# A change to a kernel

A Trainium2 kernel in raw Bass for eight cores. Each change is traced through the code before it is run; then its result is given, and at the end why.

## The inputs

From the reference program:

~~~python
kernel_name = 'mk_conv_seq_d1_conv_nchw512_aa349c'
_drawn_inputs = setup_inputs
def setup_inputs(seed: int = 0):
    np.random.seed(seed)
    _w = jnp.asarray
    def _rec_inputs():
        import jax
        import jax.numpy as jnp
        _gk = jax.random.key(seed)
        x = -0.000125 + 0.9999 * jax.random.normal(jax.random.fold_in(_gk, 1), (4, 512, 128, 128), jnp.float32)
        return x
    x = _rec_inputs()
    def _L0_conv_setup():
        import jax, jax.numpy as jnp
        import numpy as np
        DIM = 512
        NB = 8
        BS = DIM // NB
        MODES = (64, 33)
        LAM = 0.01
        B, H, W = (4, 128, 128)
        def _complex_linear(zr, zi, wr, wi, br, bi):
            yr = jnp.einsum('bhwni,nij->bhwnj', zr, wr) - jnp.einsum('bhwni,nij->bhwnj', zi, wi) + br
            yi = jnp.einsum('bhwni,nij->bhwnj', zr, wi) + jnp.einsum('bhwni,nij->bhwnj', zi, wr) + bi
            return (yr, yi)
        def _softshrink(y, lam):
            return jnp.sign(y) * jnp.maximum(jnp.abs(y) - lam, 0.0)
        key = jax.random.key(seed)
        ks = jax.random.split(key, 10)
        f32 = jnp.float32
        return {'x': jax.random.normal(ks[0], (B, DIM, H, W), dtype=f32), 'w1_real': jax.random.normal(ks[1], (NB, BS, BS), dtype=f32) * 0.02, 'w1_imag': jax.random.normal(ks[2], (NB, BS, BS), dtype=f32) * 0.02, 'b1_real': jax.random.normal(ks[3], (NB, BS), dtype=f32) * 0.02, 'b1_imag': jax.random.normal(ks[4], (NB, BS), dtype=f32) * 0.02, 'w2_real': jax.random.normal(ks[5], (NB, BS, BS), dtype=f32) * 0.02, 'w2_imag': jax.random.normal(ks[6], (NB, BS, BS), dtype=f32) * 0.02, 'b2_real': jax.random.normal(ks[7], (NB, BS), dtype=f32) * 0.02, 'b2_imag': jax.random.normal(ks[8], (NB, BS), dtype=f32) * 0.02, 'fuse_w': jax.random.normal(ks[9], (DIM, DIM), dtype=f32) * 0.02}
    _L0_conv_all = _L0_conv_setup()
    _L0_conv_in = {k: v for k, v in _L0_conv_all.items() if k in ('w1_real', 'w1_imag', 'b1_real', 'b1_imag', 'w2_real', 'w2_imag', 'b2_real', 'b2_imag', 'fuse_w', )}
    del _L0_conv_all
    return {
        "x": x,
        "L0_conv_w1_real": _L0_conv_in["w1_real"],
        "L0_conv_w1_imag": _L0_conv_in["w1_imag"],
        "L0_conv_b1_real": _L0_conv_in["b1_real"],
        "L0_conv_b1_imag": _L0_conv_in["b1_imag"],
        "L0_conv_w2_real": _L0_conv_in["w2_real"],
        "L0_conv_w2_imag": _L0_conv_in["w2_imag"],
        "L0_conv_b2_real": _L0_conv_in["b2_real"],
        "L0_conv_b2_imag": _L0_conv_in["b2_imag"],
        "L0_conv_fuse_w": _L0_conv_in["fuse_w"],
    }
def setup_inputs(seed=0):
    import zlib
    import numpy as np
    out = dict(_drawn_inputs(seed))
    spreads = {}
    factors = {'L0_conv_w1_real': 8.0,
     'L0_conv_w1_imag': 8.0,
     'L0_conv_b1_real': 8.0,
     'L0_conv_b1_imag': 8.0,
     'L0_conv_w2_real': 8.0,
     'L0_conv_w2_imag': 8.0,
     'L0_conv_b2_real': 8.0,
     'L0_conv_b2_imag': 8.0}
    for name, (base, spread) in spreads.items():
        noise = np.random.default_rng([zlib.crc32(name.encode()), seed]).standard_normal(out[name].shape)
        drawn = base * np.exp(spread * noise) if base else spread * noise
        out[name] = jnp.asarray(drawn.astype(out[name].dtype))
    for name, factor in factors.items():
        out[name] = (out[name] * factor).astype(out[name].dtype)
    return out
~~~

## The kernel

This version passes the check below.

~~~python
from contextlib import ExitStack
import concourse.bass as bass
from concourse import mybir
B, C, H, W = 4, 512, 128, 128
NB, BS = 8, 64
KH, KW = 64, 33
LAM = 0.01
P = 128
CORES = 8
CB = C // P
HO = H * B // CORES
R2 = 2 * KW
SN = R2
NCONST = 2 * R2 + 2 * KH + 3 * P
FOLDS = 4
FIRST = CB - 1
XC = 16
XB = 4
X_CHUNKS = P // XC
S1_C = 8
S1_JOBS = P // S1_C
S2_JOBS = (KW + 7) // 8
LN = 352
L_JOBS = KH * KW // LN
T_JOBS = 5
KN = KW - 1
I1_KW = 4
I1_JOBS = KN // (2 * I1_KW)
EB = 4
MLP_ORDER = (("s2", 0), ("s2", 1), ("l1", 0), ("s2", 2), ("l1", 1), ("l2", 0), ("s2", 3),
             ("l1", 2), ("s2", 4), ("l2", 1), ("l1", 3), ("l2", 2), ("l1", 4), ("l2", 3), ("l1", 5),
             ("t", 0), ("t", 1), ("l2", 4), ("l2", 5))
S1_PAIR_BEFORE = (("s2", 0), ("l1", 1), ("l1", 2), ("l1", 3), ("l1", 4), ("l1", 5))
FIRST_ORDER = (("s1", 2), ("row", 0), ("s1", 6), ("s2", 0), ("s1", 2), ("s2", 1), ("s1", 2), ("l1", 0), ("s2", 2), ("l1", 1), ("l2", 0), ("s1", 2),
               ("l1", 2), ("l2", 1), ("l2", 2), ("s1", 2), ("t", 0), ("row", 1), ("next", 2), ("s2", 3), ("s2", 4), ("next", 2), ("l1", 3), ("s2", 5),
               ("next", 2), ("l1", 4), ("l2", 3), ("next", 2), ("l1", 5), ("l2", 4), ("next", 2), ("l2", 5), ("t", 1), ("next", 2))
I2_BEFORE = (("s2", 1), ("s2", 2), ("s2", 3))
ETB = 3
TH = 4
TP = TH * W
TILES = HO // TH
L_PAIRS = 3
def mlp_parts(cb, j):
    return [(j // L_PAIRS, 2 * (j % L_PAIRS) + i) if cb == 0 else (i, j) for i in range(2)]
def mlp_input(cb, j):
    return j if cb == 0 else ((j + 1) * LN - 1) // KH // 8
def results(cb, j):
    if cb == 0:
        return L_PAIRS * (j % 2) + j // 2 + 2 if j < T_JOBS - 1 else L_JOBS
    return -(-min(16 * (j // 2 + 1), KW) * KH // LN)
def s2_count(cb, j):
    return cb * S2_JOBS + (cb > 0) + j + 1
AHEAD = [(0, k) for k in range(FIRST)] + [(1, 0), (1, 1), (0, CB - 1), (1, 2), (1, CB - 1)]
PIECES = AHEAD + [(m, k) for m in range(TILES) for k in range(CB) if (m, k) not in AHEAD]
TURN = {piece: n for n, piece in enumerate(PIECES)}
def forward_jobs():
    last = CB - 1
    jobs = []
    first_s1 = iter([("s1", j, 0) for j in range(S1_JOBS)])
    def last_rows_back(cb):
        return [("i1", 3, cb), ("i0", 0, cb)]
    for cb in range(CB):
        next_s1 = iter([("s1", j, cb + 1) for j in range(S1_JOBS)] if cb < last else [])
        def some_s1(n=1):
            return [job for _, job in zip(range(n), next_s1)]
        for stage, j in FIRST_ORDER if cb == 0 else MLP_ORDER:
            if cb == 0:
                if stage == "s1":
                    jobs += [job for _, job in zip(range(j), first_s1)]
                elif stage == "next":
                    jobs += some_s1(j)
                else:
                    jobs.append((stage, j, cb))
                continue
            if cb == last and (stage, j) in I2_BEFORE:
                jobs.append(("i2", I2_BEFORE.index((stage, j)), cb))
            if (stage, j) in S1_PAIR_BEFORE:
                jobs += some_s1(2)
            jobs.append((stage, j, cb))
            if cb == last and (stage, j) == ("s2", 0):
                jobs += last_rows_back(cb - 1)
        if cb < last:
            jobs += some_s1(2)
            jobs += [("i1", 0, cb), ("i1", 1, cb), ("t", 2, cb), ("t", 3, cb), ("t", 4, cb)]
            jobs += some_s1(S1_JOBS) + [("i1", 2, cb)] + (last_rows_back(cb) if cb < last - 1 else [])
        else:
            jobs += [("i1", 0, cb), ("i1", 1, cb), ("t", 2, cb), ("t", 3, cb), ("mix", 0, cb), ("t", 4, cb), ("i1", 2, cb), ("i1", 3, cb)]
            jobs += [("mix_next", 0, cb), ("i0", 0, cb), ("i2", FIRST, cb), ("i2", FIRST + 1, cb), ("mix", 1, cb), ("i2", FIRST + 2, cb)]
            jobs += [("mix_next", 1, cb)] + [("i2", j, cb) for j in range(FIRST + 3, len(AHEAD))]
    return jobs
def slots():
    free, slot_of, before, user = [0, 1, 2, 3], [], [], {}
    for n, (stage, j, cb) in enumerate(JOBS):
        if stage == "mix_next":
            slot_of.append(None)
            before.append(None)
            continue
        slot = free.pop(0)
        if stage != "mix":
            free.append(slot)
        slot_of.append(slot)
        before.append(user.get(slot))
        user[slot] = n
        if (stage, j, cb) == ("t", 3, CB - 1):
            free = [free[0], free[2], free[3], free[1]]
    return slot_of, before, free
JOBS = forward_jobs()
SLOT, BEFORE, I2_SLOTS = slots()
DONE = {job: n + 1 for n, job in enumerate(JOBS)}
COPIES = list(JOBS)
COPIES.remove(("i1", 1, CB - 1))
COPIES.insert(COPIES.index(("t", 3, CB - 1)) + 1, ("i1", 1, CB - 1))
def spectral_mix(nc, xw, xp, mlp, bias, fuse_t, const, x_mid, out, spill, rows):
    fp32 = mybir.dt.float32
    fp32r = mybir.dt.float32r
    ALU = mybir.AluOpType
    ACT = mybir.ActivationFunctionType
    spill_store = spill.rearrange("k h (r m) c -> k (h r) m c", r=2)
    spill_load = spill.rearrange("k h m c -> k m h c")
    with ExitStack() as ctx:
        def sb(name, shape, dt=fp32):
            return ctx.enter_context(nc.sbuf_tensor(name, shape, dt))
        def sem(name):
            return ctx.enter_context(nc.semaphore(name))
        cst = sb("cst", [P, NCONST])
        f_w = [cst[:, n * SN:(n + 1) * SN] for n in range(2)]
        f_h = [cst[:, 2 * SN + n * KH:2 * SN + (n + 1) * KH] for n in range(2)]
        g_h, g_w, ident = [cst[:, 2 * SN + P * n:2 * SN + P * (n + 1)] for n in range(1, 4)]
        g_parts = sb("g_parts", [P, 2, W], fp32r)
        fuse_raw = sb("fuse_raw", [P, CB, C])
        with nc.sbuf_tensor("fold", [P, FOLDS, 2, S1_C, H // 2], fp32) as fold:
            pass
        fuse_hi = sb("fuse_hi", [P, CB, C], fp32r)
        fuse_lo = sb("fuse_lo", [P, CB, C], fp32r)
        mlp_w = sb("mlp_w", [P, 2, 4, P])
        mlp_b = sb("mlp_b", [P, 4])
        shrink_b = sb("shrink_b", [P, 2, 2])
        zero = sb("zero", [P, 4, BS])
        xbuf = sb("xbuf", [P, XB, XC * H])
        xc = xbuf[:, :, :].rearrange("p n (c s h) -> p n c s h", s=2, h=H // 2)
        xt = xbuf[:, :, :].rearrange("p n (k q) -> p n k q", k=CB)
        modes = sb("modes", [P, 2, KW * KH])
        modes_k = modes[:, :, :].rearrange("p g (m k) -> p g m k", k=KH)
        shrunk = sb("shrunk", [P, 2, 2, 2, LN])
        with nc.sbuf_tensor("V", [P, KW, P], fp32) as V:
            pass
        sb("V_first", [P, KW * P - 4 * LN])
        hid = sb("hid", [P, 2, 2, LN])
        with nc.sbuf_tensor("row_parts", [P, 2, C], fp32) as row_parts:
            pass
        E_hi = sb("E_hi", [P, EB, 2 * I1_KW, P], fp32r)
        E_lo = sb("E_lo", [P, EB, 2 * I1_KW, P], fp32r)
        e0 = sb("e0", [P, CB, HO])
        with nc.sbuf_tensor("Bw", [P, 2, R2, P], fp32) as Bw:
            pass
        et, u_hi, u_lo = [], [], []
        for m in range(2):
            et.append(sb(f"et{m}", [P, TH, C], fp32r))
        u_hi.append(sb("u_hi0", [P, CB, TP], fp32r))
        u_lo.append(sb("u_lo0", [P, CB, TP], fp32r))
        sb("Bw_rest0", [P, P * R2 - 2 * (TH * C + CB * TP)])
        et.append(sb("et2", [P, TH, C], fp32r))
        u_hi.append(sb("u_hi1", [P, CB, TP], fp32r))
        u_lo.append(sb("u_lo1", [P, CB, TP], fp32r))
        ot_even = sb("ot_even", [P, CB, TP])
        sb("Bw_rest1", [P, P * R2 - TH * C - 3 * CB * TP])
        modes_flat = modes[:, :, :].rearrange("p g n -> p (g n)")
        u_odd, ot_odd = [modes_flat[:, n * CB * TP:(n + 1) * CB * TP].rearrange("p (k q) -> p k q", q=TP) for n in range(2)]
        u = [fuse_raw[:, :, :], u_odd]
        ot = [ot_even[:, :, :], ot_odd]
        ps = ctx.enter_context(nc.psum_tensor("ps", [P, 8, 512], fp32))
        Bw_first = Bw[:, 0, :, :].rearrange("p m c -> p (m c)").rearrange("p (g m c) -> p g m c", g=2, c=BS)
        def bw_out(cb, c0):
            if cb == 0:
                return Bw_first[0:P - 1, c0 // BS, :, c0 % BS:c0 % BS + 4]
            return Bw[0:P - 1, cb % 2, :, c0:c0 + 4]
        def bank(n, half):
            return ps[:, 2 * SLOT[n] + half, :]
        def s1_out(n, half):
            return bank(n, half)[0:P - 1, 0:4 * SN].rearrange("p (c m) -> p m c", m=SN)[:, 0:R2, :]
        def slot(n, p0):
            return ps[p0:p0 + 64, 2 * SLOT[n]:2 * SLOT[n] + 2, :].rearrange("p a n -> p (a n)")
        def i2_out(m, k):
            turn = TURN[m, k]
            slot = SLOT[JOBS.index(("i2", turn, CB - 1))] if turn < len(AHEAD) else I2_SLOTS[(turn - len(AHEAD)) % 2]
            return ps[:, 2 * slot:2 * slot + 2, :].rearrange("p a n -> p (a n)").rearrange("p (h g w) -> p h g w", g=2, w=W)
        def mix_out(o):
            return bank(JOBS.index(("mix", o // 2, CB - 1)), o % 2)
        row_x_in, row_out, row_in = sem("row_x_in"), sem("row_out"), [sem(f"row_in{n}") for n in range(2)]
        fold_even, fold_odd = sem("fold_even"), sem("fold_odd")
        f_w_in, const_in, g_hi_ready, g_ready = sem("f_w_in"), sem("const_in"), sem("g_hi_ready"), sem("g_ready")
        fuse_in, fuse_hi_ready, fuse_lo_ready = sem("fuse_in"), sem("fuse_hi_ready"), sem("fuse_lo_ready")
        zeroed, w_in, b_in, wneg_ready = sem("zeroed"), sem("w_in"), sem("b_in"), sem("wneg_ready")
        negb_ready, shrink_b_ready = sem("negb_ready"), sem("shrink_b_ready")
        x_first_in = sem("x_first_in")
        x_in = [sem(f"x_in{n}") for n in range(XB)]
        job_done = sem("job_done")
        PER = {"row_act": 2, "b_act": S1_JOBS, "b_dve": S1_JOBS, "z_act": S2_JOBS, "z_dve": S2_JOBS, "h_act": L_JOBS, "y_act": L_JOBS,
               "v_act": T_JOBS - 1, "v_dve": T_JOBS, "e0_act": 1, "e_act": I1_JOBS, "e_dve": I1_JOBS, "u_ready": 0}
        evac = {n: sem(n) for n in PER}
        pos_ready, d_ready = sem("pos_ready"), sem("d_ready")
        SPILLS = 2 * 16
        spilled = [sem(f"spilled{n}") for n in range(EB)]
        head_spilled = sem("head_spilled")
        et_in = [sem(f"et_in{n}") for n in range(ETB)]
        et_early_in = [sem(f"et_early_in{n}") for n in range(ETB)]
        et_third_in = [sem(f"et_third_in{n}") for n in range(2)]
        i2_done, mix_done = sem("i2_done"), sem("mix_done")
        ux_ready, u_ready, uhi_ready, ulo_ready = sem("ux_ready"), evac["u_ready"], sem("uhi_ready"), sem("ulo_ready")
        out_ready = sem("out_ready")
        stored = [sem(f"stored{n}") for n in range(2)]
        block = ctx.enter_context(nc.Block())
        def chunk_in(eng, n):
            q = n * S1_C // XC
            if n == 0:
                eng.wait_ge(x_first_in, 16)
            else:
                eng.wait_ge(x_in[q % XB], (q // XB + 1) * 16)
        def fold_parts(n):
            c0 = n * S1_C % XC
            return [xc[:, n * S1_C // XC % XB, c0:c0 + S1_C, half, :] for half in range(2)]
        def row_load(eng, cb):
            if cb == 0:
                for g in range(2):
                    eng.dma_start(Bw_first[P - 1:P, g, :, :], rows[:, :, g * BS:(g + 1) * BS]).then_inc(row_in[0], 16)
            else:
                eng.dma_start(Bw[P - 1:P, cb % 2, :, :], rows[:, :, cb * P:(cb + 1) * P]).then_inc(row_in[cb % 2], 16)
        def spilled_modes(eng, s):
            eng.wait_ge(spilled[s % EB], (s // EB + 1) * SPILLS)
        def spilled_blocks(eng, blocks):
            for s in range(blocks * I1_JOBS - EB, blocks * I1_JOBS):
                spilled_modes(eng, s)
        def et_loads(m):
            return 1 + m // ETB * CB
        def tile_in(eng, m):
            eng.wait_ge(x_in[m % XB], (CB * X_CHUNKS // XB + m // XB + 1) * 16)
        @block.sync
        def _(sp):
            sp.dma_start(cst[:, 0:2 * SN], const[:, 0:2 * SN]).then_inc(f_w_in, 16)
            for half in range(2):
                part = slice(half * S1_C * H, (half + 1) * S1_C * H)
                sp.dma_start(xbuf[:, 0, part], xw[0, :, part]).then_inc(x_in[0] if half else x_first_in, 16)
            def spill_modes(cb, j, rows, done):
                s = cb * I1_JOBS + j
                for part, (E, ready) in enumerate(((E_hi, "e_act"), (E_lo, "e_dve"))):
                    sp.wait_ge(evac[ready], s + 1)
                    m, p0, p1 = part * KN + 2 * I1_KW * j, 2 * rows.start, 2 * rows.stop
                    sp.dma_start(spill_store[cb, p0:p1, m:m + 2 * I1_KW, :].rearrange("p m c -> p (m c)"),
                                 E[p0:p1, s % EB, :, :].bitcast(fp32).rearrange("p m c -> p (m c)")).then_inc(done, 16)
            def load_modes(m, k, done):
                sp.dma_start(et[m % ETB][:, :, k * P:(k + 1) * P].bitcast(fp32), spill_load[k, :, m * TH:(m + 1) * TH, :]).then_inc(done, 16)
            def load_chunk(q):
                sp.dma_start(xbuf[:, q % XB, :], xw[q, :, :]).then_inc(x_in[q % XB], 16)
            def load_tile(m):
                sp.dma_start(xbuf[:, m % XB, :], xp[m, :, :]).then_inc(x_in[m % XB], 16)
            load_chunk(1)
            sp.dma_start(cst[:, 2 * SN:NCONST], const[:, 2 * SN:NCONST]).then_inc(const_in, 16)
            for q in range(2, XB):
                load_chunk(q)
            for stage, j, cb in JOBS:
                if stage == "s1" and (j + 1) * S1_C % XC == 0:
                    q = cb * X_CHUNKS + (j + 1) * S1_C // XC - 1 + XB
                    sp.wait_ge(fold_even, cb * S1_JOBS + j + 1)
                    sp.wait_ge(fold_odd, cb * S1_JOBS + j + 1)
                    if q < CB * X_CHUNKS:
                        load_chunk(q)
                    else:
                        load_tile(q - CB * X_CHUNKS)
                    if q == 2 * XB - 1:
                        sp.dma_start(row_parts[:, 0, P:C], x_mid[:, P:C]).then_inc(row_x_in, 16)
                    if q == 2 * X_CHUNKS:
                        sp.dma_start(fuse_raw[:, :, :], fuse_t.rearrange("(k c) o -> c k o", c=P)).then_inc(fuse_in, 16)
                elif (stage, j, cb) in (("s2", S2_JOBS, 0), ("s2", S2_JOBS - 1, 1)):
                    sp.wait_ge(job_done, DONE[stage, j, cb])
                    sp.wait_ge(row_out, 2 * 16)
                    row_load(sp, cb + 2)
                elif stage == "i1" and cb < FIRST:
                    spill_modes(cb, j, range(HO), spilled[j % EB])
                elif (stage, j, cb) == ("s2", S2_JOBS - 1, CB - 2):
                    sp.wait_ge(job_done, DONE[stage, j, cb])
                    spilled_blocks(sp, FIRST - 1)
                    for m in range(2):
                        for k in range(FIRST - 1):
                            load_modes(m, k, et_early_in[m])
                elif (stage, j, cb) == ("s2", 1, CB - 1):
                    spilled_blocks(sp, FIRST)
                    for m in range(2):
                        load_modes(m, FIRST - 1, et_third_in[m])
                elif (stage, j, cb) == ("s2", S2_JOBS - 1, CB - 1):
                    sp.wait_ge(job_done, DONE[stage, j, cb])
                    for k in range(FIRST):
                        load_modes(2, k, et_early_in[2])
            head, tail = range(2 * TH), range(2 * TH, HO)
            for j in range(I1_JOBS - 2):
                spill_modes(CB - 1, j, range(HO), spilled[j % EB])
            for j in range(I1_JOBS - 2, I1_JOBS):
                spill_modes(CB - 1, j, head, head_spilled)
            for j in range(I1_JOBS - 2):
                spilled_modes(sp, FIRST * I1_JOBS + j)
            sp.wait_ge(head_spilled, 2 * SPILLS)
            for m in range(2):
                load_modes(m, FIRST, et_in[m])
            for j in range(I1_JOBS - 2, I1_JOBS):
                spill_modes(CB - 1, j, tail, spilled[j % EB])
            spilled_blocks(sp, CB)
            load_modes(2, FIRST, et_in[2])
            def store(m, k0, k1):
                sp.wait_ge(out_ready, m * CB + k1)
                sp.dma_start(out[m, :, k0 * TP:k1 * TP], ot[m % 2][:, k0:k1, :].rearrange("p k q -> p (k q)")).then_inc(stored[m % 2], 16)
            for m in range(ETB, TILES):
                last_read = TURN[m - ETB, CB - 1]
                if last_read < len(AHEAD):
                    sp.wait_ge(job_done, DONE["i2", last_read, CB - 1])
                else:
                    sp.wait_ge(i2_done, last_read + 1 - len(AHEAD))
                for k in range(CB):
                    load_modes(m, k, et_in[m % ETB])
                if m >= XB:
                    store(m - XB, 0, CB)
                    load_tile(m)
            for m in range(TILES - XB, TILES - 1):
                store(m, 0, CB)
            for k in range(CB):
                store(TILES - 1, k, k + 1)
            for n in range(2):
                sp.wait_ge(stored[n], (TILES // 2 + (n == (TILES - 1) % 2) * (CB - 1)) * 16)
        @block.tensor
        def _(pe):
            mm = nc.tensor.matmul
            def taken(stage, j, cb):
                n = j + 1
                counts = {"row": {"row_act": n}, "s1": {"b_act": n, "b_dve": n}, "s2": {"z_act": n, "z_dve": n}, "l1": {"h_act": n}, "l2": {"y_act": n},
                          "t": {"v_act": min(n, T_JOBS - 1), "v_dve": n}, "i0": {"e0_act": n}, "i1": {"e_dve": n}, "i2": {"u_ready": n}, "mix": {}, "mix_next": {}}[stage]
                if stage == "s2":
                    return {"z_act": s2_count(cb, j), "z_dve": s2_count(cb, j)}
                return {name: cb * PER[name] + v for name, v in counts.items()}
            def inverse_w(m, k):
                turn = TURN[m, k]
                if turn == 0:
                    pe.wait_ge(g_ready, 1)
                if m < 2 and k < FIRST - 1:
                    pe.wait_ge(et_early_in[m], (FIRST - 1) * 16)
                elif m < 2 and k < FIRST:
                    pe.wait_ge(et_third_in[m], 16)
                elif m < ETB and k < FIRST:
                    pe.wait_ge(et_early_in[m], FIRST * 16)
                else:
                    pe.wait_ge(et_in[m % ETB], et_loads(m) * 16)
                if turn >= len(AHEAD) + 2:
                    pe.wait_ge(u_ready, turn - 1)
                elif turn >= len(AHEAD):
                    user = max(n for n in range(len(JOBS)) if SLOT[n] == I2_SLOTS[turn - len(AHEAD)])
                    for name, v in taken(*JOBS[user]).items():
                        pe.wait_ge(evac[name], v)
                for h in range(TH):
                    last = mm(i2_out(m, k)[:, h, :, :], et[m % ETB][:, h, k * P:(k + 1) * P], g_parts[:, :, :], start=True, stop=True)
                return last
            def mix(m, o, k):
                w_hi, w_lo = fuse_hi[:, k, o * P:(o + 1) * P], fuse_lo[:, k, o * P:(o + 1) * P]
                mm(mix_out(o), w_hi, u_hi[m % 2][:, k, :], start=(k == 0), stop=False)
                mm(mix_out(o), w_hi, u_lo[m % 2][:, k, :], start=False, stop=False)
                return mm(mix_out(o), w_lo, u_hi[m % 2][:, k, :], start=False, stop=(k == CB - 1))
            def parts_ready(m, k):
                pe.wait_ge(uhi_ready, TURN[m, k] + 1)
                pe.wait_ge(ulo_ready, TURN[m, k] + 1)
            def forward_job(n, stage, j, cb):
                def wait_for(inputs):
                    before = taken(*JOBS[BEFORE[n]]) if BEFORE[n] is not None else {}
                    for name in {**before, **inputs}:
                        pe.wait_ge(evac[name], max(before.get(name, 0), inputs.get(name, 0)))
                if stage == "s1":
                    wait_for({})
                    step = cb * S1_JOBS + j
                    pe.wait_ge(fold_even, step + 1)
                    pe.wait_ge(fold_odd, step + 1)
                    for i in range(S1_C):
                        for odd in range(2):
                            h0 = odd * H // 2
                            last = mm(bank(n, i // 4)[h0:h0 + H // 2, (i % 4) * SN:(i % 4 + 1) * SN],
                                      fold[:, step % FOLDS, odd, i, :], f_w[odd], start=True, stop=True)
                elif stage == "row":
                    wait_for({})
                    pe.wait_ge(row_x_in, (j + 1) * 16)
                    c0, c1 = (P, C) if j else (0, P)
                    last = mm(bank(n, 0)[0:R2, c0:c1], f_w[0], row_parts[:, 0, c0:c1], start=True, stop=True)
                elif stage == "s2":
                    wait_for(taken("s1", S1_JOBS // 2 - 1 if cb == 0 and j < 3 else S1_JOBS - 1, cb))
                    if j == 0:
                        pe.wait_ge(row_in[cb % 2], (2, 1, 3, 2)[cb] * 16)
                    if j == 0 and cb == 0:
                        pe.wait_ge(const_in, 16)
                    g, a = j // 3, j % 3
                    if cb == 0 and a == 2:
                        for r in range(2):
                            last = mm(bank(n, r)[0:BS, 0:KH], Bw_first[:, g, r * KW + KN, :], f_h[r], start=True, stop=True)
                    else:
                        for i in range(8 if cb == 0 else min(8, KW - 8 * j)):
                            kw = 16 * a + 2 * i if cb == 0 else 8 * j + i
                            for r in range(2):
                                o = bank(n, i // 4)[:, i % 4 * P + r * KH:i % 4 * P + (r + 1) * KH]
                                for p in range(2):
                                    if cb == 0:
                                        w = Bw_first[:, g, r * KW + kw + p, :]
                                    else:
                                        w = Bw[:, cb % 2, r * KW + kw, p * BS:(p + 1) * BS]
                                    last = mm(o[p * BS:(p + 1) * BS], w, f_h[r], start=True, stop=True)
                elif stage in ("l1", "l2"):
                    parts = mlp_parts(cb, j)
                    if stage == "l1":
                        layer, src = 0, [modes[:, g, chunk * LN:(chunk + 1) * LN] for g, chunk in parts]
                        wait_for(taken("s2", mlp_input(cb, j), cb))
                    else:
                        layer, src = 2, [hid[:, j % 2, i, :] for i in range(2)]
                        wait_for(taken("l1", j, cb))
                    if j == 0:
                        pe.wait_ge(wneg_ready, cb + 1)
                    for i in range(2):
                        last = mm(bank(n, i)[:, 0:LN], mlp_w[:, cb % 2, layer + parts[i][0], :], src[i], start=True, stop=True)
                elif stage == "t":
                    wait_for({})
                    if j % 2 == 0 or cb == 0:
                        pe.wait_ge(d_ready, cb * L_JOBS + results(cb, j))
                    cols = [(j % 2, 16 * (j // 2) + 2 * i) for i in range(8)] if j < T_JOBS - 1 else [(0, KW - 2), (1, KW - 2)]
                    for i, (g, kw) in enumerate(cols):
                        last = nc.tensor.transpose(bank(n, i // 4)[:, (i % 4) * P:(i % 4 + 1) * P],
                                                   modes[:, g, kw * KH:(kw + 2) * KH], ident)
                elif stage == "i0":
                    wait_for(taken("t", T_JOBS - 1, cb))
                    last = mm(bank(n, 0)[:, 0:P], V[:, KN, :], g_h, start=True, stop=True)
                elif stage == "i2":
                    wait_for({})
                    last = inverse_w(*PIECES[j])
                elif stage == "mix_next":
                    for k in range(FIRST):
                        last = mix(0, 2 * j + 1, k)
                elif stage == "mix":
                    wait_for({})
                    if j == 0:
                        pe.wait_ge(fuse_hi_ready, 1)
                        pe.wait_ge(fuse_lo_ready, 1)
                    for k in range(FIRST):
                        parts_ready(0, k)
                    for k in range(FIRST):
                        last = mix(0, 2 * j, k)
                else:
                    kw0 = 2 * I1_KW * j
                    wait_for(taken("t", 2 * (kw0 // 16) + 1, cb))
                    for i in range(2):
                        last = mm(bank(n, i), g_h, V[:, kw0 + i * I1_KW:kw0 + (i + 1) * I1_KW, :], start=True, stop=True)
                last.then_inc(job_done, 1)
            pe.wait_ge(f_w_in, 16)
            for n, job in enumerate(JOBS):
                forward_job(n, *job)
            for m in range(TILES):
                for o in range(CB):
                    if m + 1 < TILES and (m + 1, o) not in AHEAD:
                        inverse_w(m + 1, o).then_inc(i2_done, 1)
                    if m == 0:
                        if o == 0:
                            parts_ready(0, CB - 1)
                        mix(0, o, CB - 1).then_inc(mix_done, 1)
                        continue
                    pe.wait_ge(out_ready, (m - 1) * CB + o + 1)
                    for k in range(CB):
                        if o == 0:
                            parts_ready(m, k)
                        last = mix(m, o, k)
                    last.then_inc(mix_done, 1)
        @block.scalar
        def _(act):
            copy = nc.scalar.activation
            def raise_u(m, k):
                act.wait_ge(u_ready, TURN[m, k] + 1)
                if m >= 2:
                    act.wait_ge(mix_done, (m - 1) * CB)
                copy(u_hi[m % 2][:, k, :], u[m % 2][:, k, :], ACT.Copy).then_inc(uhi_ready, 1)
            def forward_job(n, stage, j, cb):
                if stage in ("mix", "mix_next"):
                    return
                if stage == "i2":
                    if j >= FIRST:
                        raise_u(*PIECES[j])
                    elif j:
                        raise_u(*PIECES[j - 1])
                    return
                act.wait_ge(job_done, DONE[stage, j, cb])
                if stage == "s1":
                    copy(bw_out(cb, S1_C * j), s1_out(n, 0), ACT.Copy).then_inc(evac["b_act"], 1)
                elif stage == "row":
                    c0, c1 = (P, C) if j else (0, P)
                    copy(row_parts[0:R2, 1, c0:c1], bank(n, 0)[0:R2, c0:c1], ACT.Copy).then_inc(evac["row_act"], 1)
                    act.wait_ge(evac["row_act"], j + 1)
                    act.dma_start(rows[0, :, c0:c1], row_parts[0:R2, 1, c0:c1]).then_inc(row_out, 16)
                elif stage == "s2":
                    z = slot(n, 0).rearrange("p (m r h) -> p r m h", r=2, h=KH)
                    if cb == 0:
                        g, a = j // 3, j % 3
                        if a == 2:
                            copy(modes_k[0:64, g, KN, :], bank(n, 0)[0:64, 0:KH], ACT.Copy).then_inc(evac["z_act"], 1)
                        else:
                            copy(modes_k[0:64, g, 16 * a:16 * a + 16:2, :], z[:, 0, :, :], ACT.Copy)
                            copy(modes_k[64:128, g, 16 * a:16 * a + 16:2, :], z[:, 1, :, :], ACT.Copy).then_inc(evac["z_act"], 1)
                        return
                    m = min(8, KW - 8 * j)
                    copy(modes_k[0:64, 0, 8 * j:8 * j + m, :], z[:, 0, 0:m, :], ACT.Copy)
                    copy(modes_k[64:128, 0, 8 * j:8 * j + m, :], z[:, 1, 0:m, :], ACT.Copy).then_inc(evac["z_act"], 1)
                elif stage == "l1":
                    if j == 0:
                        act.wait_ge(b_in, (cb + 1) * 16)
                    for i, (g, _) in enumerate(mlp_parts(cb, j)):
                        last = copy(hid[:, j % 2, i, :], bank(n, i)[:, 0:LN], ACT.Gelu, bias=mlp_b[:, g:g + 1])
                    last.then_inc(evac["h_act"], 1)
                elif stage == "l2":
                    step = cb * L_JOBS + j
                    if step >= 2:
                        act.wait_ge(d_ready, step - 1)
                    if j == 0:
                        act.wait_ge(shrink_b_ready, cb + 1)
                    for sign in range(2):
                        for i, (g, _) in enumerate(mlp_parts(cb, j)):
                            last = copy(shrunk[:, j % 2, sign, i, :], bank(n, i)[:, 0:LN], ACT.Relu, scale=1.0 - 2 * sign,
                                        bias=shrink_b[:, sign, g:g + 1])
                    last.then_inc(evac["y_act"], 1)
                elif stage == "t":
                    if j < T_JOBS - 1:
                        m, c = 16 * (j // 2), BS * (j % 2)
                        d = slot(n, 0).rearrange("p (i r c) -> p i r c", r=2, c=BS)
                        copy(V[0:64, m:m + 16:2, c:c + BS], d[:, :, 0, :], ACT.Copy)
                        copy(V[64:128, m:m + 16:2, c:c + BS], d[:, :, 1, :], ACT.Copy).then_inc(evac["v_act"], 1)
                elif stage == "i0":
                    copy(e0[:, cb, :], bank(n, 0)[:, 0:P:2], ACT.Copy, scale=1.0 / W).then_inc(evac["e0_act"], 1)
                else:
                    s = cb * I1_JOBS + j
                    if s >= EB:
                        spilled_modes(act, s - EB)
                    both = ps[:, 2 * SLOT[n]:2 * SLOT[n] + 2, :].rearrange("p a (m c) -> p (a m) c", c=P)
                    copy(E_hi[:, s % EB, :, :], both, ACT.Copy).then_inc(evac["e_act"], 1)
            act.dma_start(row_parts[:, 0, 0:P], x_mid[:, 0:P]).then_inc(row_x_in, 16)
            for job in COPIES:
                n = JOBS.index(job)
                if job == ("s1", 5, 0):
                    act.wait_ge(row_out, 16)
                    row_load(act, 0)
                if job == ("s2", 4, 0):
                    act.wait_ge(row_out, 2 * 16)
                    row_load(act, 1)
                if job == ("t", 0, 0):
                    act.wait_ge(const_in, 16)
                    copy(g_parts[:, 0, :], g_w, ACT.Copy).then_inc(g_hi_ready, 1)
                if job == ("l1", 2, CB - 1):
                    raise_u(0, FIRST - 1)
                forward_job(n, *job)
                if job == ("s1", S1_JOBS - 1, CB - 1):
                    act.wait_ge(fuse_in, 16)
                    copy(fuse_hi[:, :, :], fuse_raw[:, :, :], ACT.Copy).then_inc(fuse_hi_ready, 1)
            for m, k in PIECES[len(AHEAD):]:
                raise_u(m, k)
        @block.vector
        def _(dve):
            copy = nc.vector.tensor_copy
            def form_u(m, k, ahead=False):
                s = TURN[m, k]
                if ahead:
                    dve.wait_ge(job_done, DONE["i2", s, CB - 1])
                else:
                    dve.wait_ge(i2_done, s + 1 - len(AHEAD))
                if s == 0:
                    dve.wait_ge(fuse_lo_ready, 1)
                if k == 0:
                    tile_in(dve, m)
                if (m, k) in ((0, 0), (0, FIRST)):
                    dve.wait_ge(evac["e0_act"], CB if k else FIRST)
                if m >= 2:
                    dve.wait_ge(uhi_ready, TURN[m - 2, k] + 1)
                    dve.wait_ge(ulo_ready, TURN[m - 2, k] + 1)
                rows = u[m % 2][:, k, :].rearrange("p (h w) -> p h w", w=W)
                x_in_tile = xt[:, m % XB, k, :].rearrange("p (h w) -> p h w", w=W)
                for h in range(TH):
                    last = nc.vector.scalar_tensor_tensor(rows[:, h, :], i2_out(m, k)[:, h, 0, :], e0[:, k, m * TH + h:m * TH + h + 1],
                                                          x_in_tile[:, h, :], ALU.add, ALU.add)
                last.then_inc(ux_ready, 1)
                dve.wait_ge(ux_ready, s + 1)
                nc.vector.tensor_tensor(rows, i2_out(m, k)[:, :, 1, :], rows, ALU.add).then_inc(u_ready, 1)
            def forward_job(n, stage, j, cb):
                if stage in ("i0", "mix", "mix_next", "l1", "row"):
                    return
                if stage == "i2":
                    form_u(*PIECES[j], ahead=True)
                    return
                if stage == "l2":
                    step = cb * L_JOBS + j
                    dve.wait_ge(evac["y_act"], step + 1)
                    if cb == 0:
                        g, chunk = mlp_parts(cb, j)[0]
                        z = modes[:, g, chunk * LN:(chunk + 2) * LN].rearrange("p (i n) -> p i n", n=LN)
                    else:
                        z = modes[:, :, j * LN:(j + 1) * LN]
                    nc.vector.tensor_tensor(z, shrunk[:, j % 2, 0, :, :], z, ALU.subtract).then_inc(pos_ready, 1)
                    dve.wait_ge(pos_ready, step + 1)
                    nc.vector.tensor_tensor(z, z, shrunk[:, j % 2, 1, :, :], ALU.subtract).then_inc(d_ready, 1)
                    return
                if stage == "i1":
                    s = cb * I1_JOBS + j
                    dve.wait_ge(evac["e_act"], s + 1)
                    if s >= EB:
                        spilled_modes(dve, s - EB)
                    both = ps[:, 2 * SLOT[n]:2 * SLOT[n] + 2, :].rearrange("p a (m c) -> p (a m) c", c=P)
                    nc.vector.tensor_tensor(E_lo[:, s % EB, :, :], both, E_hi[:, s % EB, :, :].bitcast(fp32),
                                            ALU.subtract).then_inc(evac["e_dve"], 1)
                    return
                dve.wait_ge(job_done, DONE[stage, j, cb])
                if stage == "s1":
                    copy(bw_out(cb, S1_C * j + 4), s1_out(n, 1)).then_inc(evac["b_dve"], 1)
                    step = cb * S1_JOBS + j
                    if step % 2 and step + 1 < CB * S1_JOBS:
                        fold_back(step + 1)
                        fold_back(step + 2)
                elif stage == "s2":
                    z = slot(n, 64).rearrange("p (m r h) -> p r m h", r=2, h=KH)
                    if cb == 0:
                        g, a = j // 3, j % 3
                        if a == 2:
                            copy(modes_k[64:128, g, KN, :], bank(n, 1)[0:64, 0:KH]).then_inc(evac["z_dve"], 1)
                        else:
                            copy(modes_k[0:64, g, 16 * a + 1:16 * a + 16:2, :], z[:, 0, :, :])
                            copy(modes_k[64:128, g, 16 * a + 1:16 * a + 16:2, :], z[:, 1, :, :]).then_inc(evac["z_dve"], 1)
                        return
                    m = min(8, KW - 8 * j)
                    copy(modes_k[0:64, 1, 8 * j:8 * j + m, :], z[:, 0, 0:m, :])
                    copy(modes_k[64:128, 1, 8 * j:8 * j + m, :], z[:, 1, 0:m, :]).then_inc(evac["z_dve"], 1)
                else:
                    d = slot(n, 64).rearrange("p (i r c) -> p i r c", r=2, c=BS)
                    if j < T_JOBS - 1:
                        m, c = 16 * (j // 2), BS * (j % 2)
                        copy(V[0:64, m + 1:m + 16:2, c:c + BS], d[:, :, 0, :])
                        copy(V[64:128, m + 1:m + 16:2, c:c + BS], d[:, :, 1, :]).then_inc(evac["v_dve"], 1)
                    else:
                        v = V[:, KW - 1, :].rearrange("p (i c) -> p i c", c=BS)
                        copy(v[0:64], d[:, 0:2, 0, :])
                        copy(v[64:128], d[:, 0:2, 1, :]).then_inc(evac["v_dve"], 1)
            def fold_back(n):
                chunk_in(dve, n)
                there, back = fold_parts(n)
                nc.vector.tensor_tensor(fold[:, n % FOLDS, 1, :, :], there, back, ALU.subtract).then_inc(fold_odd, 1)
            fold_back(0)
            fold_back(1)
            for job in COPIES:
                n = JOBS.index(job)
                if job == ("t", 1, 0):
                    dve.wait_ge(g_hi_ready, 1)
                    nc.vector.tensor_tensor(g_parts[:, 1, :], g_w, g_parts[:, 0, :].bitcast(fp32), ALU.subtract).then_inc(g_ready, 1)
                if job == ("s2", 0, CB - 1):
                    dve.wait_ge(fuse_hi_ready, 1)
                    nc.vector.tensor_tensor(fuse_lo[:, :, :], fuse_raw[:, :, :], fuse_hi[:, :, :].bitcast(fp32),
                                            ALU.subtract).then_inc(fuse_lo_ready, 1)
                forward_job(n, *job)
            def finish(m, o):
                if m >= 2 and o == 0:
                    dve.wait_ge(stored[m % 2], m // 2 * 16)
                dve.wait_ge(mix_done, m * CB + o + 1)
                nc.vector.tensor_tensor(ot[m % 2][:, o, :], mix_out(o), xt[:, m % XB, o, :], ALU.add).then_inc(out_ready, 1)
            for m in range(TILES):
                for k in range(CB):
                    if m + 1 < TILES and (m + 1, k) not in AHEAD:
                        form_u(m + 1, k)
                    if k:
                        finish(m, k - 1)
                finish(m, CB - 1)
        @block.gpsimd
        def _(pool):
            nc.gpsimd.memset(zero[:, :, :], 0.0).then_inc(zeroed, 1)
            pool.wait_ge(zeroed, 1)
            def fold_up(cb, j0, j1):
                for n in range(cb * S1_JOBS + j0, cb * S1_JOBS + j1):
                    chunk_in(pool, n)
                    if n >= FOLDS:
                        pool.wait_ge(job_done, DONE["s1", (n - FOLDS) % S1_JOBS, (n - FOLDS) // S1_JOBS])
                    there, back = fold_parts(n)
                    nc.gpsimd.tensor_tensor(fold[:, n % FOLDS, 0, :, :], there, back, ALU.add).then_inc(fold_even, 1)
            def ask_weights(cb):
                if cb >= 2:
                    pool.wait_ge(evac["y_act"], (cb - 1) * L_JOBS)
                pool.dma_start(mlp_w[:, cb % 2, :, :], mlp[cb, :, :, :]).then_inc(w_in, 16)
            def negate_weights(cb, folded):
                w = mlp_w[:, cb % 2, :, :]
                pool.wait_ge(w_in, cb * 16 + 16)
                pool.wait_ge(fold_even, folded)
                if cb:
                    pool.wait_ge(shrink_b_ready, cb)
                nc.gpsimd.tensor_tensor(w[64:128, :, 0:BS], zero[64:128, :, :], w[64:128, :, 0:BS],
                                        ALU.subtract).then_inc(wneg_ready, 1)
            def load_bias(cb):
                if cb:
                    pool.wait_ge(evac["y_act"], cb * L_JOBS)
                pool.dma_start(mlp_b[:, :], bias[cb, :, :]).then_inc(b_in, 16)
                pool.wait_ge(b_in, cb * 16 + 16)
                pool.wait_ge(wneg_ready, cb + 1)
                nc.gpsimd.tensor_tensor(shrink_b[:, 1, :], zero[:, 0, 0:2], mlp_b[:, 2:4], ALU.subtract).then_inc(negb_ready, 1)
                nc.gpsimd.tensor_scalar(shrink_b[:, 0, :], mlp_b[:, 2:4], LAM, None, ALU.subtract)
                pool.wait_ge(negb_ready, cb + 1)
                nc.gpsimd.tensor_scalar(shrink_b[:, 1, :], shrink_b[:, 1, :], LAM, None, ALU.subtract).then_inc(shrink_b_ready, 1)
            for cb in range(CB):
                early = S1_JOBS // 2 if cb == 0 else FOLDS
                fold_up(cb, 0, early)
                ask_weights(cb)
                negate_weights(cb, cb * S1_JOBS + early)
                pool.wait_ge(wneg_ready, cb + 1)
                if cb == 0:
                    load_bias(cb)
                fold_up(cb, early, S1_JOBS)
                if cb:
                    load_bias(cb)
            for m, k in PIECES:
                pool.wait_ge(uhi_ready, TURN[m, k] + 1)
                if m >= 2:
                    pool.wait_ge(mix_done, (m - 1) * CB)
                nc.gpsimd.tensor_tensor(u_lo[m % 2][:, k, :], u[m % 2][:, k, :], u_hi[m % 2][:, k, :].bitcast(fp32),
                                        ALU.subtract).then_inc(ulo_ready, 1)
def fold_rows():
    there = list(range(1, H // 2)) + [0]
    return there + [H - h for h in there[:-1]] + [H // 2]
def transform_tables(shift):
    import numpy as np
    rows = (np.arange(H) + shift) % H
    t = 2 * np.pi * np.outer(rows, np.arange(KH)) / H
    f = 2 * np.pi * np.outer(np.arange(W), np.roll(np.arange(KW), -1)) / W
    back_h = t[0:HO].T
    back_w = f[:, :KN].T
    g_h = np.stack([np.concatenate([np.cos(back_h), -np.sin(back_h)], 0), np.concatenate([np.sin(back_h), np.cos(back_h)], 0)], 2)
    g_w = np.concatenate([np.cos(back_w), np.cos(back_w), -np.sin(back_w), -np.sin(back_w)], 0) * 2 / H
    q = 2 * np.pi * np.outer(fold_rows()[0:H // 2], np.arange(KH)) / H
    even, odd = np.cos(q), np.sin(q)
    odd[-1] = (-1.0) ** np.arange(KH) - 1
    odd_im = -odd
    odd_im[-1] = odd[-1]
    parts = [np.concatenate([np.cos(f), -np.sin(f)], 1) / W, np.concatenate([-np.sin(f), np.cos(f)], 1) / W,
             np.concatenate([even, odd], 0), np.concatenate([even, odd_im], 0),
             g_h.reshape(P, P), g_w, np.eye(P)]
    return np.concatenate(parts, 1).astype(np.float32)
def kernel(x, L0_conv_w1_real, L0_conv_w1_imag, L0_conv_b1_real, L0_conv_b1_imag,
           L0_conv_w2_real, L0_conv_w2_imag, L0_conv_b2_real, L0_conv_b2_imag, L0_conv_fuse_w):
    import numpy as np
    import concourse.bacc as bacc
    from concourse.bass_utils import run_bass_kernel_spmd
    def stacked(wr, wi):
        wr, wi = np.asarray(wr), np.asarray(wi)
        return np.concatenate([np.concatenate([wr, wi], 2), np.concatenate([wi, wr], 2)], 1)
    layers = [stacked(L0_conv_w1_real, L0_conv_w1_imag), stacked(L0_conv_w2_real, L0_conv_w2_imag)]
    mlp = np.stack([w.reshape(CB, 2, P, P) for w in layers], 1).transpose(0, 3, 1, 2, 4).reshape(CB, P, 4, P)
    biases = [np.concatenate([np.asarray(r), np.asarray(i)], 1) for r, i in
              ((L0_conv_b1_real, L0_conv_b1_imag), (L0_conv_b2_real, L0_conv_b2_imag))]
    bias = np.stack([v.reshape(CB, 2, P) for v in biases], 1).transpose(0, 3, 1, 2).reshape(CB, P, 4)
    shared = {"mlp": np.ascontiguousarray(mlp), "bias": np.ascontiguousarray(bias),
              "fuse_t": np.ascontiguousarray(np.asarray(L0_conv_fuse_w).T)}
    x = np.asarray(x)
    in_maps = []
    for core in range(CORES):
        image, shift = core // 2, core % 2 * HO
        rolled = np.concatenate([x[image][:, shift:], x[image][:, :shift]], 1)
        folded = x[image][:, fold_rows()]
        xw = folded.reshape(CB * X_CHUNKS, XC, H, W).transpose(0, 3, 1, 2).reshape(CB * X_CHUNKS, W, XC * H)
        x_mid = x[image][:, H // 2].T
        xp = rolled[:, 0:HO].reshape(CB, P, TILES, TP).transpose(2, 1, 0, 3).reshape(TILES, P, CB * TP)
        in_maps.append({"xw": np.ascontiguousarray(xw), "xp": np.ascontiguousarray(xp), **shared, "const": transform_tables(shift), "x_mid": np.ascontiguousarray(x_mid)})
    nc = bacc.Bacc("TRN2", target_bir_lowering=False, num_devices=CORES)
    aps = [nc.dram_tensor(n, a.shape, mybir.dt.float32, kind="ExternalInput").ap() for n, a in in_maps[0].items()]
    out = nc.dram_tensor("out", (TILES, P, CB * TP), mybir.dt.float32, kind="ExternalOutput").ap()
    spill = nc.dram_tensor("spill", (CB, HO, 4 * KN, P), mybir.dt.float32, kind="Internal").ap()
    rows = nc.dram_tensor("rows", (1, R2, C), mybir.dt.float32, kind="Internal").ap()
    spectral_mix(nc, *aps, out, spill, rows)
    r = run_bass_kernel_spmd(nc, in_maps, core_ids=list(range(CORES)))
    halves = [r.results[core]["out"].reshape(TILES, P, CB, TP).transpose(2, 1, 0, 3).reshape(C, HO, W) for core in range(CORES)]
    return np.stack([np.concatenate(halves[2 * b:2 * b + 2], 1) for b in range(B)])
~~~

## The check

Each version is built for the chip and then run in the instruction-level simulator with its race detector on. The run must end, and the outputs must be finite and agree with the reference within bounds. A version can fail by a data race, a semaphore race, a deadlock, NaN or inf, wrong values, a read of memory that it has not written, or a refusal by the build. The simulator fills memory that was never written with NaN and refuses most reads of bytes that still belong to an earlier tile.

## Change 1, to the kernel above

~~~diff
--- before.py
+++ after.py
@@ -187,7 +187,7 @@
         def mix_out(o):
             return bank(JOBS.index(("mix", o // 2, CB - 1)), o % 2)
         row_x_in, row_out, row_in = sem("row_x_in"), sem("row_out"), [sem(f"row_in{n}") for n in range(2)]
-        fold_even, fold_odd = sem("fold_even"), sem("fold_odd")
+        fold_even, fold_odd, fold_odd_late = sem("fold_even"), sem("fold_odd"), sem("fold_odd_late")
         f_w_in, const_in, g_hi_ready, g_ready = sem("f_w_in"), sem("const_in"), sem("g_hi_ready"), sem("g_ready")
         fuse_in, fuse_hi_ready, fuse_lo_ready = sem("fuse_in"), sem("fuse_hi_ready"), sem("fuse_lo_ready")
         zeroed, w_in, b_in, wneg_ready = sem("zeroed"), sem("w_in"), sem("b_in"), sem("wneg_ready")
@@ -216,6 +216,12 @@
                 eng.wait_ge(x_first_in, 16)
             else:
                 eng.wait_ge(x_in[q % XB], (q // XB + 1) * 16)
+        def folded(eng, n):
+            eng.wait_ge(fold_even, n + 1)
+            if n < S1_JOBS:
+                eng.wait_ge(fold_odd, n + 1)
+            else:
+                eng.wait_ge(fold_odd_late, n + 1 - S1_JOBS)
         def fold_parts(n):
             c0 = n * S1_C % XC
             return [xc[:, n * S1_C // XC % XB, c0:c0 + S1_C, half, :] for half in range(2)]
@@ -260,8 +266,7 @@
             for stage, j, cb in JOBS:
                 if stage == "s1" and (j + 1) * S1_C % XC == 0:
                     q = cb * X_CHUNKS + (j + 1) * S1_C // XC - 1 + XB
-                    sp.wait_ge(fold_even, cb * S1_JOBS + j + 1)
-                    sp.wait_ge(fold_odd, cb * S1_JOBS + j + 1)
+                    folded(sp, cb * S1_JOBS + j)
                     if q < CB * X_CHUNKS:
                         load_chunk(q)
                     else:
@@ -371,8 +376,7 @@
                 if stage == "s1":
                     wait_for({})
                     step = cb * S1_JOBS + j
-                    pe.wait_ge(fold_even, step + 1)
-                    pe.wait_ge(fold_odd, step + 1)
+                    folded(pe, step)
                     for i in range(S1_C):
                         for odd in range(2):
                             h0 = odd * H // 2
@@ -612,7 +616,7 @@
                 if stage == "s1":
                     copy(bw_out(cb, S1_C * j + 4), s1_out(n, 1)).then_inc(evac["b_dve"], 1)
                     step = cb * S1_JOBS + j
-                    if step % 2 and step + 1 < CB * S1_JOBS:
+                    if step % 2 and step + 1 < S1_JOBS:
                         fold_back(step + 1)
                         fold_back(step + 2)
                 elif stage == "s2":
@@ -677,14 +681,18 @@
                         pool.wait_ge(job_done, DONE["s1", (n - FOLDS) % S1_JOBS, (n - FOLDS) // S1_JOBS])
                     there, back = fold_parts(n)
                     nc.gpsimd.tensor_tensor(fold[:, n % FOLDS, 0, :, :], there, back, ALU.add).then_inc(fold_even, 1)
+                    if cb:
+                        nc.gpsimd.tensor_tensor(fold[:, n % FOLDS, 1, :, :], there, back, ALU.subtract).then_inc(fold_odd_late, 1)
             def ask_weights(cb):
                 if cb >= 2:
                     pool.wait_ge(evac["y_act"], (cb - 1) * L_JOBS)
                 pool.dma_start(mlp_w[:, cb % 2, :, :], mlp[cb, :, :, :]).then_inc(w_in, 16)
-            def negate_weights(cb, folded):
+            def negate_weights(cb, n):
                 w = mlp_w[:, cb % 2, :, :]
                 pool.wait_ge(w_in, cb * 16 + 16)
-                pool.wait_ge(fold_even, folded)
+                pool.wait_ge(fold_even, n)
+                if cb:
+                    pool.wait_ge(fold_odd_late, n - S1_JOBS)
                 if cb:
                     pool.wait_ge(shrink_b_ready, cb)
                 nc.gpsimd.tensor_tensor(w[64:128, :, 0:BS], zero[64:128, :, :], w[64:128, :, 0:BS],
~~~

### Trace

1. The diff, hunk by hunk.
 - Semaphores: adds `fold_odd_late`.
 - Helper `folded(eng, n)`: waits `fold_even >= n+1`, then `fold_odd >= n+1` for n < 16, else `fold_odd_late >= n-15`.
 - Sync: the refill of `xbuf` waits through `folded`.
 - Tensor: the s1 job waits through `folded`.
 - Vector: `fold_back` follows an s1 copy only while `step + 1 < S1_JOBS`.
 - GpSimd: for `cb` >= 1, `fold_up` also writes `fold[:, n % FOLDS, 1]`. `negate_weights` renames its parameter to `n` and gains a wait on `fold_odd_late`.

2. Counts on the Vector side. `S1_JOBS = P // S1_C = 16`. The two calls before the loop fold n = 0 and 1. Step 1 folds 2 and 3, step 7 folds 8 and 9, and step 13 folds 14 and 15. Step 15 gives 16 < 16, false, so nothing more is folded. `fold_odd` ends at 16. The helper asks at most n+1 = 16, at n = 15. No job is unfolded and none is folded twice.

3. Counts on the GpSimd side. `fold_up(1, 0, 4)` covers n = 16..19 and raises `fold_odd_late` to 4; `fold_up(1, 4, 16)` takes it to 16; blocks 2 and 3 take it to 48. The Tensor queue asks 1 at n = 16, 17 at n = 32, and 48 at n = 63. All match. Each of the two odd semaphores has one producing engine, so no foreign increment can meet a wait.

4. Does the new odd write overtake the matmuls that still read the slot? At n = 16, slot 0, `pool.wait_ge(job_done, DONE["s1", (n - FOLDS) % S1_JOBS, ...])` is for s1 job 12, the previous user of slot 0. It stands before both `tensor_tensor` calls. At n = 40 it is step 36, i.e. ("s1", 4, 2), slot 0; at n = 63 it is step 59, slot 3. The wait covers both halves, since the job reads `fold[:, step % FOLDS, odd, i, :]` for odd 0 and 1 and only the last matmul increments. The Trainium skill says matmuls complete in program order, so that increment covers the earlier ones.

5. Is the Vector write of the same odd half ordered before the GpSimd write? `fold_back(12)` wrote slot 0 and raised `fold_odd` to 13. The Tensor queue waited for 13 before s1 job 12, whose `job_done` the GpSimd queue waits for at n = 16. For slots 1 to 3 the pairs are 13/17, 14/18 and 15/19, with the same chain. The changeover is ordered.

6. Input of the new instruction. `chunk_in(pool, n)` runs before both folds. For n = 16, q = 8, it waits `x_in[0] >= 48`: chunks 0 (second half), 4 and 8 give exactly 48. `fold_parts` gives the same views the Vector engine used. Both operands and the output are fp32 SBUF with 128 partitions and an [8, 64] free shape, and an even fold with the same shapes already runs there. No PSUM is touched.

7. Can the refill overwrite `xbuf` while the odd fold reads it? The refill comes at odd j. At cb = 1, j = 1 the step is 17, q = 8 + 1 - 1 + 4 = 12, overwriting buffer 0, held by chunk 8 (n = 16, 17). `folded(sp, 17)` waits `fold_even >= 18` and `fold_odd_late >= 2`, which covers n = 16 and n = 17. At the end, step 63 waits 64 and 48 before `load_tile(3)`. The counts cover every lower n only if increments come in order; the skill describes the GpSimd queue as strict FIFO, and an instruction completes only when all eight cores are done with it. Each core serves its own 16 partitions in the same order, so instruction N cannot be completed on all cores after N+1 is.

8. Do the even and odd folds need a wait between them? The skill warns that consecutive Pool instructions are no barrier between cores. Both only read `xbuf` and write disjoint halves of a `fold` slot, with operands all at partitions 0 to 127. Neither reads the other's output, so nothing stale can be read.

9. `negate_weights`. At cb = 0, n = 8: `fold_even >= 8`, reached by `fold_up(0, 0, 8)`. At cb = 1, n = 20: `fold_even >= 20`, `fold_odd_late >= 4`. At cb = 3, n = 52: 52 and 36, and 16 + 16 + 4 = 36. All these increments come from instructions issued earlier on the same queue, so no wait is for something behind it. The parameter no longer hides the function `folded`, and the body's `fold_even` wait uses `n`.

10. Deadlock. Could moving the odd fold behind GpSimd waits close a cycle? `ask_weights(2)` waits `y_act >= 6`, all of l2 in block 0. Ahead of it are all folds of block 1 and `load_bias(1)`, which waits for the same 6. The s1 jobs of block 1 that stand in block 0's order need only folds before that wait. `load_bias(2)` waits 12, after block 2's folds, and those s1 jobs stand in block 1. The s1 job already needed `fold_even` from this position, and the odd fold follows it without a further wait, so no new edge reaches backwards. The Vector queue only loses waits on `x_in`.

11. Lost side effects: did the removed `fold_odd` waits order anything else?
 - PSUM slots: `wait_for` takes `taken(*JOBS[BEFORE[n]])`, with `b_dve`, `z_dve`, `v_dve`, `e_dve` or `u_ready`, or the Scalar counterpart for jobs Vector does not read.
 - `Bw`: s2 waits for `b_act` and `b_dve` of all 16 copies; copies for block cb+2 wait for a later `job_done`.
 - `modes`: `z_dve` and `d_ready` are waited for explicitly; `V` has `v_act` and `v_dve`.
 - `E_lo`: the spill waits for `e_dve`.
 None rests on `fold_odd`.

12. `fold` shares bytes with later tensors: 4*2*8*64*4 = 16384 bytes, equal to `fuse_hi` plus `fuse_lo` at 8192 each. The Scalar copy into `fuse_hi` follows `job_done` of the last s1 job, and that job waited for `fold_odd_late >= 48`, so all odd writes and matmul reads are over. `fuse_lo` follows `fuse_hi_ready`.

13. Tile phase on Vector. `tile_in(dve, 0)` waits `x_in[0] >= (8 + 0 + 1) * 16 = 144`: eight chunk loads plus tile 0. Successive loads on that semaphore are separated by `folded(sp, ...)`, and the folds behind it waited on `x_in`. The next increment, tile 4, comes after `store(0, 0, CB)`, which waits for Vector's `out_ready`. Skipped intermediate waits leave no ambiguity.

14. Values: `there - back` in fp32 with operands in the same order as `fold_back`. The arithmetic is unchanged.

15. Weighing. No fault was found in counts, slots, buffers or queue order. The riskiest new access is the GpSimd write of `fold[:, 0, 1]` at n = 16, over bytes written by Vector and read by s1 job 12; the `pool.wait_ge(job_done, ...)` line at the top of `fold_up`, together with the Tensor queue's `fold_odd` wait, closes it. The forecast is a pass.

Verdict before the run: it passes the check (chance of passing: 95 in 100).

### Result

The version passed the check. It also gave the right result on a Trainium2 chip.

## Why change 1 passed

A near version failed with a semaphore race:

~~~text
SemaphoreRace: Pool (I-6026) increments semaphore 105:fold_odd from 14 to 15 and is not ordered after SP (I-80)'s wait for it >= 14, which can be met by DVE (I-4874) (incremented it to 14) and also by this update: on hardware the wait may pass after either.
~~~

From that version to this one:

~~~diff
--- before.py
+++ after.py
@@ -188,5 +188,5 @@
             return bank(JOBS.index(("mix", o // 2, CB - 1)), o % 2)
         row_x_in, row_out, row_in = sem("row_x_in"), sem("row_out"), [sem(f"row_in{n}") for n in range(2)]
-        fold_even, fold_odd = sem("fold_even"), sem("fold_odd")
+        fold_even, fold_odd, fold_odd_late = sem("fold_even"), sem("fold_odd"), sem("fold_odd_late")
         f_w_in, const_in, g_hi_ready, g_ready = sem("f_w_in"), sem("const_in"), sem("g_hi_ready"), sem("g_ready")
         fuse_in, fuse_hi_ready, fuse_lo_ready = sem("fuse_in"), sem("fuse_hi_ready"), sem("fuse_lo_ready")
@@ -217,4 +217,10 @@
             else:
                 eng.wait_ge(x_in[q % XB], (q // XB + 1) * 16)
+        def folded(eng, n):
+            eng.wait_ge(fold_even, n + 1)
+            if n < S1_JOBS:
+                eng.wait_ge(fold_odd, n + 1)
+            else:
+                eng.wait_ge(fold_odd_late, n + 1 - S1_JOBS)
         def fold_parts(n):
             c0 = n * S1_C % XC
@@ -261,6 +267,5 @@
                 if stage == "s1" and (j + 1) * S1_C % XC == 0:
                     q = cb * X_CHUNKS + (j + 1) * S1_C // XC - 1 + XB
-                    sp.wait_ge(fold_even, cb * S1_JOBS + j + 1)
-                    sp.wait_ge(fold_odd, cb * S1_JOBS + j + 1)
+                    folded(sp, cb * S1_JOBS + j)
                     if q < CB * X_CHUNKS:
                         load_chunk(q)
@@ -372,6 +377,5 @@
                     wait_for({})
                     step = cb * S1_JOBS + j
-                    pe.wait_ge(fold_even, step + 1)
-                    pe.wait_ge(fold_odd, step + 1)
+                    folded(pe, step)
                     for i in range(S1_C):
                         for odd in range(2):
@@ -679,15 +683,15 @@
                     nc.gpsimd.tensor_tensor(fold[:, n % FOLDS, 0, :, :], there, back, ALU.add).then_inc(fold_even, 1)
                     if cb:
-                        nc.gpsimd.tensor_tensor(fold[:, n % FOLDS, 1, :, :], there, back, ALU.subtract).then_inc(fold_odd, 1)
+                        nc.gpsimd.tensor_tensor(fold[:, n % FOLDS, 1, :, :], there, back, ALU.subtract).then_inc(fold_odd_late, 1)
             def ask_weights(cb):
                 if cb >= 2:
                     pool.wait_ge(evac["y_act"], (cb - 1) * L_JOBS)
                 pool.dma_start(mlp_w[:, cb % 2, :, :], mlp[cb, :, :, :]).then_inc(w_in, 16)
-            def negate_weights(cb, folded):
+            def negate_weights(cb, n):
                 w = mlp_w[:, cb % 2, :, :]
                 pool.wait_ge(w_in, cb * 16 + 16)
-                pool.wait_ge(fold_even, folded)
+                pool.wait_ge(fold_even, n)
                 if cb:
-                    pool.wait_ge(fold_odd, folded)
+                    pool.wait_ge(fold_odd_late, n - S1_JOBS)
                 if cb:
                     pool.wait_ge(shrink_b_ready, cb)
~~~

The riskiest point is the handover of the odd fold from Vector to GpSimd. At n = 16 the GpSimd queue waits for `x_in[0] >= 48` and for `job_done` of s1 job 12. That job needed only `fold_odd >= 13`, and chunk 8 was loaded after step 9. Neither puts GpSimd behind the sync queue's wait at step 13, which asks for 14, or behind Vector's increment to 14.

In the near version both engines raised `fold_odd`. The GpSimd increment for n = 16 is likely the reported 14 to 15. The message names that update, DVE's update to 14 and SP's wait for 14: either could satisfy the wait. With DVE at 13, a GpSimd increment could stand for the unfinished `fold_back(13)`, and the refill could overwrite its input (not run).

Here `.then_inc(fold_odd_late, 1)` gives GpSimd its own semaphore, and `if n < S1_JOBS:` keeps waits 1 to 16 on `fold_odd`, raised only by Vector. Waits for n >= 16 use `n + 1 - S1_JOBS`, 1 to 48. The deciding rule: an increment that could also meet a wait must be ordered after it or after the increments that it counted. The slot itself is safe, because `pool.wait_ge(job_done, ...)` stands before both folds.

The trace in hindsight. Step 3 decided it: "Each of the two odd semaphores has one producing engine", and steps 2 and 3 give ends of 16 and 48 that match the waits. Steps 4 and 5 close the slot reuse.

Step 11 is false where it says s2 waits for "all 16 copies". The line reads `S1_JOBS // 2 - 1 if cb == 0 and j < 3`, so the first three s2 jobs of block 0 wait for 8; the others wait for 16. This does not touch `fold_odd`.

The pass settles, for the simulator, the doubts about the changeover at n = 16, the `xbuf` refills and the wait cycle of step 10. The chip's right result comes from its own run.

To carry over. When part of a counted stream of work moves to a second engine, check whether its increments can reach a semaphore while waits for the first engine's counts are still open and those counts are not yet reached. A separate semaphore with its counts rebased, as here, removes that doubt.
